# A change to a kernel

A Trainium2 kernel in raw Bass. Each change is traced through the code before it is run; then its result is given, and at the end why.

## The inputs

From the reference program:

~~~python
kernel_name = 'mk_gps_d2_gnn_r8_799b79'
~~~

The reference program's inputs, by name, type and shape:

~~~text
x: float32 [1250, 1024]
src: int32 [21250]
dst: int32 [21250]
L0_gnn_W: float32 [1024, 1024]
L0_gnn_b: float32 [1024]
L0_mix_Wq: float32 [1024, 1024]
L0_mix_bq: float32 [1024]
L0_mix_Wk: float32 [1024, 1024]
L0_mix_bk: float32 [1024]
L0_mix_Wv: float32 [1024, 1024]
L0_mix_bv: float32 [1024]
L0_mix_Wo: float32 [1024, 1024]
L0_mix_bo: float32 [1024]
L0_mix_projection: float32 [16, 256, 64]
L0_ffn_router_gate: float32 [1024, 8]
L0_ffn_gate_w: float32 [8, 1024, 512]
L0_ffn_up_w: float32 [8, 1024, 512]
L0_ffn_down_w: float32 [8, 512, 1024]
L1_gnn_W_self0: float32 [1024, 1024]
L1_gnn_W_neigh0: float32 [1024, 1024]
L1_gnn_b0: float32 [1024]
L1_gnn_W_self1: float32 [1024, 1024]
L1_gnn_W_neigh1: float32 [1024, 1024]
L1_gnn_b1: float32 [1024]
L1_mix_Wq: float32 [1024, 1024]
L1_mix_bq: float32 [1024]
L1_mix_Wk: float32 [1024, 1024]
L1_mix_bk: float32 [1024]
L1_mix_Wv: float32 [1024, 1024]
L1_mix_bv: float32 [1024]
L1_mix_Wo: float32 [1024, 1024]
L1_mix_bo: float32 [1024]
L1_mix_P: float32 [16, 64, 64]
L1_ffn_w12: float32 [8, 512, 1024]
L1_ffn_w3: float32 [8, 1024, 256]
L1_ffn_gate_w: float32 [8, 1024]
~~~

## The kernel

This version passes the check below. Parts that the changes do not touch are left out, as marked.

~~~python
from contextlib import ExitStack
import concourse.bass as bass
from concourse import mybir
F32 = mybir.dt.float32
F32R = mybir.dt.float32r
BF16 = mybir.dt.bfloat16
I32 = mybir.dt.int32
U32 = mybir.dt.uint32
ALU = mybir.AluOpType
ACT = mybir.ActivationFunctionType
AX = mybir.AxisListType.X
P = 128
T = 1250
D = 1024
R = 125
NT = T // R
NB = NT // 2
KD = D // P
HALF = 512
QC = 256
NQ = D // QC
# ... lines 22 to 25 left out
GROUPS = 168
# ... lines 27 to 29 left out
CH = [(0, 418), (418, 416), (834, 416)]
AC = 250
# ... lines 32 to 40 left out
FIXED = (E, 2 * T // 256 + 1)
NZERO = -(-(TABLE // P) // ZC)
EVEN = 112
# ... lines 44 to 49 stand in the diff
PTO = KVO + NH * 2 * P
B3 = PTO + KD * F0
ARENA = B3 + NT * D
class Arena:
    def __init__(self, buffers):
        self.buffers = buffers
    def __getitem__(self, index):
        parts, cols = index
        start, t = [x for x in self.buffers if x[0] <= cols.start][-1]
        return t[parts, cols.start - start:cols.stop - start]
class Chain:
    def __init__(self, eng, sem):
        self.eng, self.sem, self.n = eng, sem, 0
    def __call__(self, ins):
        ins.then_inc(self.sem, 1)
        self.n += 1
        return self.n
    def sync(self):
        self.eng.wait_ge(self.sem, self.n)
class Bank:
    def __init__(self, tensor, full, free, size=3):
        self.t, self.full, self.free, self.size, self.n = tensor, full, free, size, 0
    def take(self, pe):
        if self.n >= self.size:
            pe.wait_ge(self.free, self.n - self.size + 1)
        self.n += 1
        return self.t[:, (self.n - 1) % self.size, :]
    def read(self, eng):
        eng.wait_ge(self.full, self.n + 1)
        self.n += 1
        return self.t[:, (self.n - 1) % self.size, :]
# ... lines 81 to 86 left out
def build(nc, A, out):
    ctx = ExitStack()
    with ctx:
        def sb(name, shape, dt=F32):
            return ctx.enter_context(nc.sbuf_tensor(name, shape, dt))
        def sem(name):
            return ctx.enter_context(nc.semaphore(name))
        def dram(name, shape, dt=F32):
            return nc.dram_tensor(name, shape, dt).ap()
        with nc.sbuf_tensor("b1", [P, B2 - B1], F32) as b1, nc.sbuf_tensor("b2", [P, B3 - B2], F32) as b2:
            pass
        FR = Arena([(B1, sb("b1_split", [P, B2 - B1], F32R)), (B2, sb("b2_split", [P, B3 - B2], F32R))])
        F = Arena([(B1, b1), (B2, b2), (B3, sb("b3", [P, ARENA - B3]))])
# ... lines 100 to 103 left out
        RB = sb("RB", [P, 4, HALF])
# ... lines 105 to 115 left out
        bcol = sb("bcol", [P, 2, KD])
# ... lines 117 to 131 left out
        PV = ctx.enter_context(nc.psum_tensor("PV", [P, 3, HALF], F32))
        PS = ctx.enter_context(nc.psum_tensor("PS", [P, 3, HALF], F32))
        PA = ctx.enter_context(nc.psum_tensor("PA", [P, 2, HALF], F32))
        at_d = dram("at_d", [TABLE, 1])
        xn_d = dram("xn_d", [T, D])
        x2_d = dram("x2_d", [T + 4 * P, D])
        acc = [x2_d, out]
        wslot, spare = ecnt[:, 0:34], ecnt[:, 40:74]
        xm_d = dram("xm_d", [T, D])
# ... lines 141 to 146 stand in the diff
            return t[0:R, at:at + NT * D].rearrange("p (i d) -> p i d", d=D)
        def cols(at, t=F):
            return t[:, at:at + KD * T].rearrange("p (k t) -> p k t", t=T)
        def split_ring(g):
            first_q, after_q = mark["q_pieces"]
            at = (B1 if first_q <= g < after_q else KVO) + (g % 4) * 2 * PIECE
# ... lines 153 to 157 left out
        def row_pieces(at, order=by_quarter):
            return [cols(at)[:, 4 * kh:4 * kh + 4, i * R:(i + 1) * R]
                    for _, b in order for i in (2 * b, 2 * b + 1) for kh in range(2)]
# ... lines 161 to 164 left out
        def col_pieces(at):
            return [cols(at)[:, 2 * kq:2 * kq + 2, c * AC:(c + 1) * AC]
                    for q in range(NQ) for c in range(T // AC) for kq in range(4)]
        def pair(at, q, b):
            return rows(at)[:, 2 * b:2 * b + 2, q * QC:(q + 1) * QC]
# ... lines 170 to 174 left out
        PT = F[:, PTO:B3].rearrange("p (k f) -> p k f", f=F0)
        proj = [half[:, pr * 2 * F0:(pr + 1) * 2 * F0] for half in (F[:, PTO:B3], WHF[:, 1, 0:UNIT])
                for pr in range(KD // 2)]
        def q_feats(n):
            return RB[:, n % 6, :] if n % 6 < 4 else WHF[:, 1, UNIT + (n % 6 - 4) * HALF:UNIT + (n % 6 - 3) * HALF]
        def qf_bank(k):
            return PV[:, k, :] if k < 3 else PS[:, 2, :]
        def q_norm(step):
            return WHF[:, 1, UNIT + (2 + step % 2) * HALF:UNIT + (3 + step % 2) * HALF]
        def q_acc(step):
            return PA if step % 2 == 0 else PS[:, 0:2, :]
# ... lines 186 to 192 stand in the diff
        hot_tile = F[:, PTO + 3 * GROUPS:PTO + 3 * GROUPS + GROUPS * NT // 2].bitcast(BF16).rearrange(
            "p (g i) -> p g i", i=NT)
        def hot_row(m):
            at = m % 4 * HALF
            return rbf[:, at:at + HALF].bitcast(BF16).rearrange("p (g c) -> p g c", c=P)
        def deg_batches(j):
            return range(max(0, -(-(j - 8) // 3)), min(GROUPS // DEGS, -(-(j - 7) // 3))) if j >= 8 else range(0)
        v_heads = F[0:R, B1:B2].rearrange("p (n d) -> p n d", d=HD)
# ... lines 201 to 206 left out
        keyf, first, srcf, dstf, srcc = (F[:, PTO + a * GROUPS:PTO + (a + 1) * GROUPS] for a in range(5))
# ... lines 208 to 269 left out
        v_full, v_free = sem("v_full"), sem("v_free")
        s_full, s_free = sem("s_full"), sem("s_free")
# ... lines 272 to 280 left out
        rh_done, rl_done = sem("rh_done"), sem("rl_done")
        b_full = [sem(f"b_full{i}") for i in range(2)]
        x_in = [sem(f"x_in{i}") for i in range(5)]
# ... lines 284 to 289 stand in the diff
                                                         ("eidx_ready", "zero_ready", "table_zero", "scattered"))
        ln_var, ln_std, xn_ready = (sem(n) for n in ("ln_var", "ln_std", "xn_ready"))
        xn_st = [sem(f"xn_st{i}") for i in range(NB)]
# ... lines 293 to 298 left out
        kp_used, kv_free, qp_used, acc_free = (sem(n) for n in ("kp_used", "kv_free", "qp_used", "acc_free"))
# ... lines 300 to 308 left out
        sm_in, sm_exp = (sem(n) for n in ("sm_in", "sm_exp"))
# ... lines 310 to 318 left out
        xm_stored, xs_stored, xn_back, dinv_in, kvbd_ready = (
            sem(n) for n in ("xm_stored", "xs_stored", "xn_back", "dinv_in", "kvbd_ready"))
        eblk_ready = sem("eblk_ready")
        block = ctx.enter_context(nc.Block())
        mark = {"q_pieces": (0, 0)}
# ... lines 324 to 332 left out
        def _(pe):
# ... lines 334 to 353 left out
            def piece_used(mm, ends_bank):
                if ends_bank:
                    mm.then_inc(v_full, 1)
# ... lines 357 to 365 left out
            def turn_tile(row):
                for k0 in (0, 4):
# ... lines 368 to 371 left out
                    mm.then_inc(s_full, 1)
# ... lines 373 to 395 left out
            def linear_rows(name, bias=True, lead=None, between=None, order=by_quarter):
                mark[name] = v.n
                opened = {}
                for m, (q, b) in enumerate(order):
                    if lead is not None and m == 0:
                        lead(0)
                    if b == 0:
                        opened[q] = unit("split")
                    w = [h.rearrange("p (k n) -> p k n", k=KD) for h in unit_parts(opened[q])]
                    bank = two(v.take(pe))
                    for t in range(2):
                        for kh in range(2):
                            x = [h.rearrange("p (k t) -> p k t", k=4) for h in piece()]
                            for k in range(4):
                                mm = three(bank[0:R, t, :], [h[:, k, :] for h in x],
                                           [h[:, 4 * kh + k, :] for h in w],
                                           kh + k == 0, kh * 4 + k == KD - 1)
                            piece_used(mm, t + kh == 2)
                        if lead is not None and q + t == 0 and b + 1 < NB:
                            lead(b + 1)
                    if between:
                        between(m)
                    if b == NB - 1:
# ... lines 419 to 425 stand in the diff
                    for c in range(T // AC):
                        bank = v.take(pe)
                        for kq in range(4):
                            x = [h.rearrange("p (k t) -> p k t", k=2) for h in piece()]
                            for k2 in range(2):
                                k = 2 * kq + k2
                                for m in range(2):
                                    mm = three(bank[:, m * AC:(m + 1) * AC],
# ... lines 434 to 439 stand in the diff
            def either(product):
                before = (v.n, s.n), len(units), len(places), count["counts"][:]
                most = pe.value_load(dmax[0:1, 0:1], min_val=0, max_val=EDGES)
# ... lines 443 to 448 left out
            def neighbours_cols(parts, base, dt):
                for c in range(T // AC):
                    u = unit("counts")
                    at = count_rows(u).bitcast(dt)
                    for f in range(KD):
# ... lines 454 to 460 left out
                        mm.then_inc(v_full, 1)
                    u.end = (v_full, v.n)
            def row_tokens(layer):
# ... lines 464 to 471 left out
                mm.then_inc(v_full, 1)
# ... lines 473 to 477 left out
                mm.then_inc(v_full, 1)
# ... lines 479 to 600 left out
            for n in range(KD * NB + 1):
                if n < KD * NB:
                    pr, b = divmod(n, NB)
# ... lines 604 to 606 left out
                    for t in range(2):
                        i = 2 * b + t
                        for hh in range(2):
# ... lines 610 to 612 left out
                            if t == 1:
                                mm.then_inc(v_full, 1)
                if n >= 1:
                    m = n - 1
                    pr, b = divmod(m, NB)
                    pe.wait_ge(v_free, mark["kp"] + 2 * (m + 1))
                    if b == 0 and pr >= 2:
                        pe.wait_ge(kv_free, 2 * (pr - 1))
# ... lines 621 to 630 left out
                    mm.then_inc(kp_used, 1)
# ... lines 632 to 637 left out
            for n in range(KD * 3 + 1):
                if n < KD * 3:
                    pr, c = divmod(n, 3)
                    c0, cn = CH[c]
                    if n == KD // 2 * 3:
                        pe.wait_ge(pt_in, 48)
                    for f in range(2):
                        if n >= 1:
                            pe.wait_ge(qf_done, 4 * (n - 1) + 2 * (f + 1))
                        for hh in range(2):
                            head, at = slice(hh * HD, (hh + 1) * HD), hh * F0 + f * P
                            pe.matmul(qf_bank(2 * f + hh)[:, 0:cn], proj[pr][head, at:at + P],
                                      cols(B3)[head, pr, c0:c0 + cn], start=True, stop=True).then_inc(qf_full, 1)
                if n >= 1:
                    m = n - 1
                    pr, c = divmod(m, 3)
                    cn = CH[c][1]
# ... lines 655 to 685 left out
            def neighbours_rows(dt):
                for c in range(T // AC):
                    u = unit("counts")
                    at = count_rows(u).bitcast(dt)
                    for half in range(2):
                        for t in range(2):
                            bank = v.take(pe)
                            for j in range(NT):
                                if c + t == 0:
                                    pe.wait_ge(rl_done, NT * half + j + 1)
# ... lines 696 to 699 left out
                            mm.then_inc(v_full, 1)
                    u.end = (v_full, v.n)
                    if c >= 1:
                        turn_pair(0, c - 1)
                    if c >= 3:
                        turn_scores(0, c - 3)
                    if c >= 2:
                        route_pair(0, c - 2)
            pe.wait_ge(dmax_ready, 1)
            either(neighbours_rows)
            turn_scores(0, NB - 3)
            route_pair(0, NB - 2)
            turn_pair(0, NB - 1)
# ... lines 713 to 718 stand in the diff
                for g in range(3):
                    bank = v.take(pe)
                    for q in range(min(4, NT - 4 * g)):
                        mm = pe.transpose(bank[0:E, q * R:(q + 1) * R], gts[:, a, 4 * g + q, :], ident[0:R, 0:R])
                    mm.then_inc(v_full, 1)
            pe.matmul(v.take(pe)[0:R, 0:2 * NT * E], ones[0:R, 0:R],
                      rbf[0:R, 1024 + NT * E:1024 + 3 * NT * E], start=True, stop=True).then_inc(v_full, 1)
            pe.wait_ge(v_free, v.n)
            pe.wait_ge(s_free, s.n)
            for n in range(2 * NT):
                k, i = divmod(n, NT)
                if n >= 2:
                    pe.wait_ge(rank_used, rank_ops[n - 2])
                for c0 in range(0, T, HALF):
                    cn = min(HALF, T - c0)
                    for part in range(2):
# ... lines 735 to 785 stand in the diff
            mark["xl_ws0"] = count["piece"]
            either(lambda dt: neighbours_cols((rows(B2, FR), rows(B1, FR)), 2 * NT, dt))
            mark["agg1"] = v.n
            linear_rows("wn0", bias=False)
            def lead_h1(b):
                pe.wait_ge(res_used, 2 * NQ * NB + (NQ - 1) * NB + b + 1)
                for i in (2 * b, 2 * b + 1):
                    turn_tile(rows(B1)[:, i, :])
# ... lines 794 to 816 left out
            pe.matmul(bank[0:R, P:P + NT * E], ones[0:R, 0:R], osum, start=True, stop=True).then_inc(v_full, 1)
# ... lines 818 to 821 left out
        def _(sp):
            n_unit, n_bias = [0], [0]
            n_counts = [0, 0]
            def load(src, k=KD, lead=None):
                u = units[n_unit[0]]
                n_unit[0] += 1
                if u.stage >= 2:
                    sp.wait_ge(wl_done, 2 * (u.stage - 1))
                dst = WS[:, u.stage % 2, :]
                if lead:
# ... lines 832 to 834 left out
                sp.dma_start(dst, src).then_inc(ws_full[u.stage % 2], 16)
            def store_normed(layer, b):
                for i in (2 * b, 2 * b + 1):
# ... lines 838 to 843 stand in the diff
                    n_unit[0] += 1
                    sp.wait_ge(*places[u.place - 2].end)
                    spread(sp, WH[0:R, u.place % 2, 0:NT * AC].bitcast(F32).rearrange("p (j d) -> p j d", d=AC),
                           at_rows[:, :, c * AC:(c + 1) * AC], wc_full[u.place % 2])
                    if then:
                        then(c)
            def bias(vec, q):
                n = n_bias[0]
                n_bias[0] += 1
                if n >= 2:
                    sp.wait_ge(v_free, bias_end[n - 2])
                sp.dma_start(BI[:, n % 2, :], vec[q * QC:(q + 1) * QC].partition_broadcast(P))\
                  .then_inc(b_full[n % 2], 16)
            def square(w, q):
                load(w[:, q * QC:(q + 1) * QC].rearrange("(k p) n -> p k n", p=P))
            def linear(w, vec=None):
                for q in range(NQ):
                    square(w, q)
                    if vec is not None:
                        bias(vec, q)
# ... lines 864 to 869 left out
            for a, (col, name) in enumerate(((srcf, "src"), (dstf, "dst"))):
                sp.dma_start(col.bitcast(I32), A[name][0].rearrange("(p g) -> p g", p=P)).then_inc(edges_in, 16)
                sp.dma_start(keyt[:, 2 * P * a:2 * P * (a + 1)].bitcast(I32),
                             A[name][1].rearrange("(p g) -> p g", p=GROUPS // 2)).then_inc(edges_in, 16)
# ... lines 874 to 878 left out
            sp.dma_start(bcol[:, 0, :], A["L1_mix_bk"]).then_inc(small_in, 16)
            sp.dma_start(bcol[:, 1, :], A["L1_mix_bq"]).then_inc(small_in, 16)
            for q in range(NQ):
                square(A["L0_mix_Wk"], q)
                bias(A["L0_mix_bk"], q)
                if q == 2:
                    sp.wait_ge(eidx_ready, 2)
                    sp.dma_start(F[:, PTO:B3], A["L0_mix_projection"][:, 0:UNIT]).then_inc(pt_in, 16)
            for q in range(NQ):
                square(A["L0_mix_Wq"], q)
                bias(A["L0_mix_bq"], q)
                if q == 1:
                    sp.wait_ge(*places[2 * NQ - 1].end)
                    sp.dma_start(WHF[:, 1, 0:UNIT], A["L0_mix_projection"][:, UNIT:2 * UNIT]).then_inc(pt_in, 16)
            for q in range(NQ):
                square(A["L0_mix_Wo"], q)
                bias(A["L0_mix_bo"], q)
                if q == 1:
                    sp.wait_ge(*places[3 * NQ - 1].end)
                    sp.dma_start(WHF[:, 1, 0:UNIT], A["L0_mix_projection"][:, UNIT:2 * UNIT]).then_inc(pt_in, 16)
            for q in range(NQ):
                square(A["L0_gnn_W"], q)
                if q == 0:
                    sp.wait_ge(v_full, mark["wo0"] + 1)
                    sp.dma_start(deg_dst.bitcast(I32), A["dst"][0].rearrange("(p g) -> p g", p=P)).then_inc(ends_in, 16)
                    sp.dma_start(deg_src.bitcast(I32), A["src"][0].rearrange("(p g) -> p g", p=P)).then_inc(ends_in, 16)
            sp.wait_ge(deg_full, 1)
            sp.dma_start(gcn_b, A["L0_gnn_b"].partition_broadcast(P)).then_inc(gcn_b_in, 16)
            sp.wait_ge(scattered, 16 * GROUPS)
            counts(lambda c: store_normed(0, c - 2) if c >= 2 else None)
            gate_w, up_w, down_w = A["L0_ffn_gate_w"], A["L0_ffn_up_w"], A["L0_ffn_down_w"]
            square(gate_w[0], 0)
# ... lines 911 to 916 stand in the diff
                square(gate_w[e], 1)
                square(up_w[e], 1)
                if e + 1 < E:
                    square(gate_w[e + 1], 0)
                for m in range(2):
                    load(down_w[e][:, m * HALF:(m + 1) * HALF].rearrange("(k p) n -> p k n", p=P), 4)
            for q in range(NQ):
                if q == 2:
                    sp.wait_ge(rt_full, 1)
# ... lines 926 to 936 stand in the diff
                bias(A["L1_gnn_b0"], q)
                if q == 1:
                    sp.wait_ge(xl_done, mark["xl_wo1"])
                    for g in range(NB):
                        sp.wait_ge(xn_st[g], BOTH)
                    spread(sp, rows(B1), xn_d.rearrange("(i p) d -> p i d", p=R), xn_back)
            counts()
            linear(A["L1_gnn_W_neigh0"])
# ... lines 945 to 949 left out
            sp.wait_ge(eblk_ready, 1)
# ... lines 951 to 970 left out
        def _(pool):
# ... lines 972 to 1002 left out
            for c in range(-(-GROUPS // EQC)):
                if c < 2:
                    pool.wait_ge(v_full, mark["v0"] + (3, NB)[c])
# ... lines 1006 to 1021 left out
            for layer in range(2):
                blocks, tiles, r, _, _ = ffn_shape(layer)
                pool.wait_ge(scattered, 16 * GROUPS)
                if layer == 1:
                    pool.wait_ge(v_free, mark["weights", 0])
# ... lines 1027 to 1083 left out
        def _(act):
# ... lines 1085 to 1105 left out
            def hi_pieces(views, lead=None, extra=None, first=0, order=by_quarter):
                for j, src in list(enumerate(views))[first:]:
                    if lead and j == 0:
                        lead(0)
                    if unit_due(j, order):
                        next_unit()
                    hi_piece(src)
                    if lead and j % 4 == 3 and j // 4 + 1 < NB:
                        lead(j // 4 + 1)
                    if extra:
                        extra(j)
# ... lines 1117 to 1139 left out
            def linear_residual(at, src, lead=None, store=None, also=None, first=0, order=by_quarter,
                                then=()):
# ... lines 1142 to 1192 left out
            def experts(layer):
# ... lines 1194 to 1230 left out
                def results(b):
                    npiece = tiles * D // HALF
                    for p in range(npiece):
# ... lines 1234 to 1238 left out
                        half, t = divmod(p, tiles) if layer == 0 else (p % 2, p // 2)
# ... lines 1240 to 1290 left out
            for h in range(NH):
                if h % 2 == 0:
                    act.wait_ge(kp_used, NB * (h // 2 + 1))
                kvp = kv_acc(h // 2)[:, h % 2, 0:2 * P].rearrange("p (f c d) -> p f c d", f=2, c=2)
                dst = KV[:, h, :, :].rearrange("p f (c d) -> p f c d", c=2)
                if h % 2 == 0:
                    act.copy(dst, kvp).then_inc(kv_free, 1)
                else:
                    act.copy(dst[:, :, 1, :], kvp[:, :, 0, :]).then_inc(ac, 1)
                    act.copy(dst[:, :, 0, :], kvp[:, :, 1, :]).then_inc(kv_free, 1)
            head_pieces(NQ * NB)
            for n in range(KD * 3):
                cn = CH[n % 3][1]
                for k in range(4):
# ... lines 1305 to 1308 left out
                    act.activation(q_feats(4 * n + k)[:, 1:cn + 1], qf_bank(k)[:, 0:cn], ACT.Relu).then_inc(qf_done, 1)
# ... lines 1310 to 1333 left out
            scores_copied(0, NB - 2)
            routed_pair(0, NB - 1)
            scores_copied(0, NB - 1)
# ... lines 1337 to 1342 stand in the diff
            for g in range(NB):
                spread(act, rows(B3)[:, 2 * g:2 * g + 2, :],
                       x2_d[2 * g * R:2 * (g + 1) * R, :].rearrange("(t p) d -> p t d", p=R), x2_back[g])
            def lead_x2(b):
                if b and b + 1 < NB:
                    ln_sqrt(b + 1)
                store_xn(rows(B1), b, 2 * NT)
                turned_pair(b)
# ... lines 1351 to 1357 stand in the diff
                c0, cn = CH[c]
                act.copy(cols(B1)[:, pr, c0:c0 + cn], s.read(act)[:, 0:cn]).then_inc(s_free, 1)
                if m == 3 * KD - 3:
                    act.wait_ge(s_free, s.n)
                    for src in row_pieces(B1)[0:EARLY]:
# ... lines 1363 to 1367 left out
            def store_own(m):
                act.wait_ge(v_free, mark["ws0"] + m + 1)
# ... lines 1370 to 1382 left out
            act.wait_ge(v_free, mark["agg1"] - 4 * KD)
            for src in row_pieces(B3)[0:EARLY]:
                hi_piece(src)
            act.wait_ge(v_free, mark["agg1"])
# ... lines 1387 to 1395 left out
            act.wait_ge(v_free, mark["agg2"] - 4 * KD)
            for src in row_pieces(B3)[0:EARLY]:
                hi_piece(src)
            act.wait_ge(v_free, mark["agg2"])
# ... lines 1400 to 1416 left out
            act.wait_ge(sm_in, 2)
# ... lines 1418 to 1422 left out
        def _(ve):
# ... lines 1424 to 1440 left out
            def lo_piece(src):
                g = n_piece[0]
                n_piece[0] += 1
                hi, lo = (h.rearrange("p (k t) -> p k t", k=src.shape[1]) for h in split_ring(g))
                ve.wait_ge(xh_done, g + 1)
                ve.tensor_tensor(lo, src, hi.bitcast(F32), ALU.subtract).then_inc(xl_done, 1)
            def lo_pieces(views, evac, lead=None, after=None, first=0, order=by_quarter, then=()):
                for j, src in list(enumerate(views))[first:]:
                    if lead and j < NPIECE and j % 4 == 0:
                        lead(j // 4)
                    if unit_due(j, order):
                        next_unit()
                    lo_piece(src)
                    if evac and j >= 7 and j % 4 == 3:
                        evac((j - 7) // 4)
                    if after:
                        after(j)
                for src in then:
                    lo_piece(src)
                if evac:
                    evac(NQ * NB - 1)
            def bias(m):
                if m % NB == 0:
                    ve.wait_ge(b_full[n_bias[0] % 2], 16 * (n_bias[0] // 2 + 1))
                    n_bias[0] += 1
                return BI[0:R, (n_bias[0] - 1) % 2, :].unsqueeze(1).to_broadcast([R, 2, QC])
            def emptied(ins):
                ins.then_inc(v_free, 1)
            def bank2():
                return two(v.read(ve))[0:R, :, :]
# ... lines 1471 to 1502 left out
            def add_residual(at, with_bias, relu=False, order=by_quarter):
                def evac(m):
                    q, b = order[m]
                    o = pair(at, q, b)
                    piece = two(RB[0:R, m % 4, :])
                    n = NQ * NB * n_res[0] + m
                    if with_bias:
                        bi = bias(m)
                        emptied(ve.tensor_tensor(o, bank2(), bi, ALU.add))
                        ve.wait_ge(v_free, v.n)
                        ve.wait_ge(res_full[m % 4], BOTH * (n // 4 + 1))
                        ve.tensor_tensor(o, o, piece, ALU.add).then_inc(res_used, 1)
                    else:
                        ve.wait_ge(res_full[m % 4], BOTH * (n // 4 + 1))
                        emptied(ve.tensor_tensor(o, bank2(), piece, ALU.add))
                        ve.wait_ge(v_free, v.n)
                        if relu:
                            ve.tensor_scalar(o, o, 0.0, None, ALU.max).then_inc(res_used, 1)
                        else:
                            ve.nop().then_inc(res_used, 1)
# ... lines 1523 to 1526 left out
            def split_rows(scale=None):
                for half in range(2):
                    hc = slice(half * HALF, (half + 1) * HALF)
                    for i in range(NT):
                        n_rows[0] += 1
                        ve.wait_ge(rh_done, n_rows[0])
                        if scale is None:
                            ins = ve.tensor_tensor(rows(B1, FR)[:, i, hc], rows(B1)[:, i, hc],
                                                   rows(B2, FR)[:, i, hc].bitcast(F32), ALU.subtract)
                        else:
                            ins = ve.scalar_tensor_tensor(out=rows(B1, FR)[:, i, hc], in0=rows(B1)[:, i, hc],
# ... lines 1538 to 1553 left out
                d(ve.tensor_tensor(bounds, wide(small["slot"], w + 1), each(tile0[layer][0:R, :], 2 * NT), ALU.is_ge))
# ... lines 1555 to 1558 left out
                d(ve.scalar_tensor_tensor(out=row, in0=tile, scalar=-float(r), in1=small["slot"],
                                          op0=ALU.mult, op1=ALU.add))
# ... lines 1561 to 1581 left out
            def experts(layer):
# ... lines 1583 to 1620 left out
                def results(b):
                    npiece = tiles * D // HALF
                    for p in range(npiece):
# ... lines 1624 to 1626 left out
                        if j % 2 == 0:
                            half, t = divmod(p, tiles) if layer == 0 else (p % 2, p // 2)
# ... lines 1629 to 1678 left out
            def edges(j):
# ... lines 1680 to 1693 left out
                for m in range(edge_batches(j), edge_batches(j + 1)):
# ... lines 1695 to 1702 left out
                    for q in range(4):
                        g = 4 * m + q
                        ins = ve.scalar_tensor_tensor(out=eqs[:, q, :],
# ... lines 1706 to 1712 left out
            def evac_v(m):
                bi = bias(m)
# ... lines 1715 to 1728 left out
            def heads_bias(g):
                n = g % (NQ * NB)
                bi = bias(n)
# ... lines 1732 to 1769 left out
            def attend(step):
                pr, c = divmod(step, 3)
                c0, cn = CH[c]
# ... lines 1773 to 1852 left out
            for c in range(T // AC):
                next_unit()
                for half in range(2):
                    hc = slice(half * HALF, (half + 1) * HALF)
                    for i in (2 * c, 2 * c + 1):
# ... lines 1858 to 1861 left out
                        ve.wait_ge(v_free, v.n)
# ... lines 1863 to 1872 left out
            pr = sm("pr", NT * E, 608).rearrange("p (i e) -> p i e", e=E)
# ... lines 1874 to 1877 left out
            ve.tensor_tensor(lg, lg, z.unsqueeze(2).to_broadcast([R, NT, E]), ALU.subtract).then_inc(sm_in, 1)
# ... lines 1879 to 1901 left out
            ve.tensor_tensor(gts[:, 0, :, :], gts[:, 0, :, :], pr, ALU.add).then_inc(gates_ready, 1)
# ... lines 1903 to 1917 left out
            ve.wait_ge(v_free, v.n)
# ... lines 1919 to 1940 left out
            slot = sm("slot", 2 * NT, 224).rearrange("p (k i) -> p k i", k=2)
# ... lines 1942 to 1958 left out
            def lead_x2(b):
                if b and b + 1 < NB:
                    ln_x2(b + 1)
            def evac_v1(m):
                q, b = divmod(m, NB)
                if q == 0:
                    ve.wait_ge(xn_st[b], BOTH)
                bi = bias(m)
# ... lines 1967 to 2004 stand in the diff
            residual_done()
            def evac_own(m):
                if m >= 4:
                    ve.wait_ge(hs_st[m % 4], BOTH * (m // 4))
                bi = bias(m)
                emptied(ve.tensor_tensor(two(RB[0:R, m % 4, :]), bank2(), bi, ALU.add))
            lo_pieces(row_pieces(B2), evac_own, first=3)
# ... lines 2012 to 2045 left out
            ve.tensor_tensor(d2, mx[:, :, 1], mx[:, :, 0], ALU.subtract).then_inc(sm_in, 1)
# ... lines 2047 to 2069 left out
            ve.wait_ge(v_free, v.n)
# ... lines 2071 to 2101 left out
            slot = sm("slot", 2 * NT, 224).rearrange("p (k i) -> p k i", k=2)
# ... lines 2103 to 2118 left out
def _layout(name, a, np):
# ... lines 2120 to 2128 left out
    if name == "L1_mix_P":
        o = np.zeros((2, HD, KD, 2, HD), a.dtype)
        for h in range(2):
            o[h, :, :, h, :] = a.reshape(KD, 2, HD, HD)[:, h].transpose(2, 0, 1)
# ... lines 2133 to 2139 stand in the diff
    return a
def kernel(**inputs):
    import numpy as np
# ... lines 2143 to 2154 left out
~~~

## The check

Each version is built for the chip and then run in the instruction-level simulator with its race detector on. The run must end, and the outputs must be finite and agree with the reference within bounds. A version can fail by a data race, a semaphore race, a deadlock, NaN or inf, wrong values, a read of memory that it has not written, or a refusal by the build. The simulator fills memory that was never written with NaN and refuses most reads of bytes that still belong to an earlier tile. The race detector takes semaphore waits and drains, with what follows from them, as order. Queue order serves between TensorE's matmuls and transposes, except in the row-tile case below; on another engine it does not order a compute instruction's write after an earlier compute instruction's read, whatever the distance. It also counts as data races, when nothing orders them, two engines on one PSUM bank and 32-partition quadrant, reads included; two matmuls from different row tiles of one tiling mode into one bank and quadrant; and two Pool instructions in which different Q7 cores both read or both write the same 16 partitions, the cores being counted from each operand's start partition. A wait on an engine's compute instruction covers its earlier compute instructions. Most reads of SBUF or PSUM bytes last written under another tensor's name are refused, padding included.

## Change 1, to the kernel above

~~~diff
--- before.py
+++ after.py
@@ -44,6 +44,8 @@
 BOTH = 32
 EARLY = 4
 YRING = 8
+JRING = 4
+JOINED = 2 * 2 * KD
 B1 = 0
 B2 = B1 + 161 * 64
 KVO = B2 + NT * D
@@ -141,6 +143,8 @@
         xs_d = dram("xs_d", [T, D])
         hs_d = dram("hs_d", [T, D])
         key_d = dram("key_d", [GROUPS, P])
+        pw_d = [dram("pw_d0", [D, D]), dram("pw_d1", [D, D])]
+        pb_d = dram("pb_d", [1, D])
         deg_d = dram("deg_d", [1, T])
         rbf = RB[:, :, :].rearrange("p a b -> p (a b)")
         def rows(at, t=F):
@@ -186,7 +190,12 @@
         def kv_acc(pr):
             return PA if pr % 2 == 0 else PS[:, 0:2, :]
         kvbd = PT[:, :, P:2 * P]
-        pbd = PT[:, :, 0:P]
+        pbd = F[:, B1 + KD * D:B1 + KD * D + D].rearrange("p (k c) -> p k c", c=P)
+        pb_row = F[0:1, B1 + (KD + 1) * D:B1 + (KD + 2) * D]
+        def natural(j):
+            return F[:, B1 + j % KD * D:B1 + (j % KD + 1) * D]
+        def joined_stage(j):
+            return F[:, KVO + j % JRING * D:KVO + (j % JRING + 1) * D]
         gcn_b = F[:, PTO:PTO + D]
         degs = F[:, PTO:PTO + T]
         deg_dst, deg_src, deg_tile = (F[:, PTO + a * GROUPS:PTO + (a + 1) * GROUPS] for a in range(3))
@@ -284,6 +293,10 @@
         edges_in, small_in, pt_in, gate_in, rg1_in = (sem(n) for n in
                                                       ("edges_in", "small_in", "pt_in", "gate_in", "rg1_in"))
         gcn_b_in, p1_in = sem("gcn_b_in"), sem("p1_in")
+        nat_in = [sem(f"nat_in{i}") for i in range(KD)]
+        jw_full, jw_copied, pb_st = sem("jw_full"), sem("jw_copied"), sem("pb_st")
+        jw_st = [sem(f"jw_st{i}") for i in range(JRING)]
+        kr_done = sem("kr_done")
         consts = sem("consts")
         key_ready = sem("key_ready")
         eidx_ready, zero_ready, table_zero, scattered = (sem(n) for n in
@@ -419,7 +432,33 @@
                         opened[q].end = (v_full, v.n)
                         if bias:
                             bias_end.append(v.n)
-            def linear_cols():
+            def joined(n):
+                j, half = divmod(n, 2)
+                pr = j % KD
+                if n == 0:
+                    pe.wait_ge(p1_in, 16)
+                if half == 0:
+                    pe.wait_ge(nat_in[pr], 16 * (j // KD + 1))
+                if n >= 2:
+                    pe.wait_ge(jw_copied, n - 1)
+                for k in range(4):
+                    mm = pe.matmul(PA[:, half, k * P:(k + 1) * P],
+                                   natural(j)[:, (4 * half + k) * P:(4 * half + k + 1) * P], pbd[:, pr, :],
+                                   start=True, stop=True)
+                mm.then_inc(jw_full, 1)
+            def joined_biases():
+                pe.wait_ge(small_in, 32)
+                for half in range(2):
+                    pe.wait_ge(jw_copied, JOINED - 1 + half)
+                    for q in range(4):
+                        mm = pe.matmul(PA[0:1, half, q * P:(q + 1) * P], bcol[:, 0, 4 * half + q:4 * half + q + 1],
+                                       pbd[:, 4 * half + q, :], start=True, stop=True)
+                    mm.then_inc(jw_full, 1)
+                pe.wait_ge(jw_copied, JOINED + 1)
+                for pr in range(KD):
+                    mm = pe.matmul(PA[:, 0, 2 * pr:2 * pr + 2], pbd[:, pr, :], bcol[:, :, pr], start=True, stop=True)
+                mm.then_inc(jw_full, 1)
+            def linear_cols(between):
                 for q in range(NQ):
                     u = unit("split")
                     w = [h.rearrange("p (k n) -> p k n", k=KD) for h in unit_parts(u)]
@@ -434,6 +473,7 @@
                                                [h[:, k, m * P:(m + 1) * P] for h in w], [h[:, k2, :] for h in x],
                                                k + m == 0, k == KD - 1, skip_group_check=True)
                             piece_used(mm, kq == 3)
+                        between(q * (T // AC) + c)
                     u.end = (v_full, v.n)
             def count_rows(u):
                 return WH[0:R, u.place % 2, 0:NT * AC].rearrange("p (j d) -> p j d", d=AC)
@@ -713,6 +753,9 @@
             turn_scores(0, NB - 2)
             route_pair(0, NB - 1)
             turn_scores(0, NB - 1)
+            pe.wait_ge(sm_in, 1)
+            for n in range(6):
+                joined(n)
             pe.wait_ge(gates_ready, 1)
             gts = rbf[0:R, 1024:1024 + 3 * NT * E].rearrange("p (a i e) -> p a i e", a=3, e=E)
             for a in range(3):
@@ -735,51 +778,47 @@
                         mm = pe.matmul(choice_gates(n)[0:R, c0:c0 + cn], gatesT[:, 2 + k, i * R:(i + 1) * R],
                                        gatesT[:, part, c0:c0 + cn], start=(part == 0), stop=(part == 1))
                 mm.then_inc(rank_full, 1)
+                if n % 10 != 9:
+                    joined(6 + n - n // 10)
             pe.wait_ge(rank_used, rank_ops[2 * NT - 1])
+            for n in range(24, JOINED):
+                joined(n)
+            joined_biases()
             row_tokens(0)
+            pe.wait_ge(jw_copied, JOINED + 3)
             experts(0)
             linear_rows("v1", lead=lambda b: lead_norm(b, 2 * NT, rows(B1)))
-            pe.wait_ge(small_in, 32)
-            linear_cols()
-            pe.wait_ge(v_free, v.n)
-            pe.wait_ge(p1_in, 16)
-            mark["kp1"] = v.n
-            for n in range(2 * NT + 2):
-                if n < 2 * NT:
-                    i, half = divmod(n, 2)
-                    bank = v.take(pe)
-                    for q in range(4):
-                        pr = 4 * half + q
-                        mm = pe.matmul(bank[0:R, q * P:(q + 1) * P], cols(B3)[:, pr, i * R:(i + 1) * R],
-                                       pbd[:, pr, :], start=True, stop=True)
-                    mm.then_inc(v_full, 1)
-                if n >= 2:
-                    m = n - 2
-                    i, half = divmod(m, 2)
-                    pe.wait_ge(v_free, mark["kp1"] + m + 1)
-                    for q in range(4):
-                        pr = 4 * half + q
-                        mm = pe.matmul(PA[:, half, q * P:(q + 1) * P], RB[0:R, m % 4, q * P:(q + 1) * P],
-                                       rows(B1)[:, i, pr * P:(pr + 1) * P], start=(i == 0 and q == 0),
-                                       stop=(i == NT - 1), skip_group_check=True)
+            def key_products(pairs, b):
+                for i in (2 * b, 2 * b + 1):
+                    for pr in pairs:
+                        mm = pe.matmul(PA[:, pr // 4, pr % 4 * P:(pr % 4 + 1) * P],
+                                       rows(B3)[:, i, pr * P:(pr + 1) * P], rows(B1)[:, i, pr * P:(pr + 1) * P],
+                                       start=(i == 0 and pr % 4 == 0), stop=(i == NT - 1), skip_group_check=True)
+                return mm
+            def quarter_before(n):
+                q, b = divmod(n, NB)
+                if q:
+                    if n == NB:
+                        pe.wait_ge(v_free, mark["k1"])
+                    pe.wait_ge(kr_done, (q - 1) * NB + b + 1)
+                    key_products((2 * q - 2, 2 * q - 1), b)
+            linear_rows("k1", between=quarter_before)
+            def last_quarter(n):
+                if n == 0:
+                    pe.wait_ge(kr_done, NQ * NB)
+                    for b in range(NB):
+                        mm = key_products((KD - 2, KD - 1), b)
                     mm.then_inc(kp_used, 1)
-            linear_cols()
-            pe.wait_ge(v_free, v.n)
+            mark["q1"] = v.n
+            linear_cols(last_quarter)
             pe.wait_ge(kvbd_ready, NH)
-            mark["qp1"] = v.n
-            for n in range(3 * KD + 2):
-                if n < 3 * KD:
-                    pr, c = divmod(n, 3)
-                    c0, cn = CH[c]
-                    pe.matmul(v.take(pe)[:, 0:cn], pbd[:, pr, :], cols(B3)[:, pr, c0:c0 + cn],
-                              start=True, stop=True).then_inc(v_full, 1)
-                if n >= 2:
-                    m = n - 2
-                    pr, c = divmod(m, 3)
-                    pe.wait_ge(v_free, mark["qp1"] + m + 1)
-                    pe.matmul(s.take(pe)[:, 0:CH[c][1]], kvbd[:, pr, :], RB[:, m % 4, 0:CH[c][1]],
-                              start=True, stop=True).then_inc(s_full, 1)
-            mark["qp1_s"] = s.n
+            for n in range(3 * KD):
+                pr, c = divmod(n, 3)
+                c0, cn = CH[c]
+                if c == 0 and pr % 2 == 0:
+                    pe.wait_ge(v_free, mark["q1"] + (pr // 2 + 1) * (T // AC))
+                pe.matmul(s.take(pe)[:, 0:cn], kvbd[:, pr, :], cols(B3)[:, pr, c0:c0 + cn],
+                          start=True, stop=True).then_inc(s_full, 1)
             linear_rows("wo1")
             mark["xl_wo1"] = count["piece"]
             linear_rows("ws0")
@@ -838,6 +877,20 @@
                     sp.wait_ge(xn_ready, (1 + 2 * layer) * NT + i + 1)
                     spread(sp, xn_d[i * R:(i + 1) * R, :], xn_tile(layer, i), xn_rt[b])
                     spread(sp, acc[layer][i * R:(i + 1) * R, :], rows((B3, B1)[layer])[:, i, :], acc_init[layer])
+                    if layer == 0 and i < KD:
+                        sp.dma_start(natural(i), A["L1_mix_Wk"][i * P:(i + 1) * P, :]).then_inc(nat_in[i], 16)
+                if layer == 0 and b == NB - 1:
+                    sp.dma_start(pbd, A["L1_mix_P"]).then_inc(p1_in, 16)
+            def store_joined():
+                for j in range(2 * KD):
+                    sp.wait_ge(jw_copied, 2 * (j + 1))
+                    pr = j % KD
+                    sp.dma_start(pw_d[j // KD][:, pr * P:(pr + 1) * P].rearrange("(k p) c -> p k c", p=P),
+                                 joined_stage(j).rearrange("p (k c) -> p k c", c=P)).then_inc(jw_st[j % JRING], 16)
+                    if j < KD:
+                        sp.dma_start(natural(j), A["L1_mix_Wq"][j * P:(j + 1) * P, :]).then_inc(nat_in[j], 16)
+                sp.wait_ge(jw_copied, JOINED + 2)
+                sp.dma_start(pb_d, pb_row).then_inc(pb_st, 16)
             def counts(then=None):
                 for c in range(T // AC):
                     u = units[n_unit[0]]
@@ -911,6 +964,7 @@
             square(up_w[0], 0)
             store_normed(0, NB - 2)
             store_normed(0, NB - 1)
+            store_joined()
             for e in range(E):
                 if e:
                     square(up_w[e], 0)
@@ -926,11 +980,13 @@
                     sp.wait_ge(x2_back[0], BOTH)
                     sp.dma_start(gate_sb[:, :, :], A["L1_ffn_gate_w"].rearrange("(k p) e -> p k e", p=P))\
                       .then_inc(rg1_in, 16)
-                    sp.dma_start(pbd, A["L1_mix_P"]).then_inc(p1_in, 16)
                 square(A["L1_mix_Wv"], q)
                 bias(A["L1_mix_bv"], q)
-            linear(A["L1_mix_Wk"])
-            linear(A["L1_mix_Wq"])
+            for slot in range(JRING):
+                sp.wait_ge(jw_st[slot], 16 * (2 * KD // JRING))
+            sp.wait_ge(pb_st, 16)
+            linear(pw_d[0], pb_d[0, :])
+            linear(pw_d[1])
             linear(A["L1_mix_Wo"], A["L1_mix_bo"])
             for q in range(NQ):
                 square(A["L1_gnn_W_self0"], q)
@@ -1337,6 +1393,20 @@
             pe_ = rbf[0:R, 512:512 + NT * E]
             act.wait_ge(sm_in, 1)
             act.activation(pe_, pe_, ACT.Exp).then_inc(sm_exp, 1)
+            for n in range(JOINED):
+                j, half = divmod(n, 2)
+                act.wait_ge(jw_full, n + 1)
+                if half == 0 and j >= JRING:
+                    act.wait_ge(jw_st[j % JRING], 16 * (j // JRING))
+                act.copy(joined_stage(j)[:, half * HALF:(half + 1) * HALF], PA[:, half, :]).then_inc(jw_copied, 1)
+            for half in range(2):
+                act.wait_ge(jw_full, JOINED + half + 1)
+                act.copy(pb_row[:, half * HALF:(half + 1) * HALF], PA[0:1, half, :]).then_inc(jw_copied, 1)
+            act.wait_ge(jw_full, JOINED + 3)
+            act.copy(bcol[:, 1, :], PA[:, 0, 1:2 * KD:2]).then_inc(jw_copied, 1)
+            for slot in range(JRING):
+                act.wait_ge(jw_st[slot], 16 * (2 * KD // JRING))
+            act.wait_ge(pb_st, 16)
             experts(0)
             for q in range(YRING):
                 act.wait_ge(y_st[q], 16 * (E * 4 // YRING))
@@ -1351,7 +1421,7 @@
             ln_sqrt(0)
             ln_sqrt(1)
             hi_pieces(row_pieces(B2), lead=lead_x2)
-            hi_pieces(col_pieces(B2))
+            hi_pieces(row_pieces(B2))
             hi_pieces(col_pieces(B2))
             for m in range(3 * KD):
                 pr, c = divmod(m, 3)
@@ -1967,38 +2037,38 @@
                 emptied(ve.tensor_tensor(pair(B1, q, b), bank2(), bi, ALU.add))
             ln_x2(0)
             ln_x2(1)
-            lo_pieces(row_pieces(B2), evac_v1, lead=lead_x2, then=col_pieces(B2)[0:3])
-            ve.wait_ge(small_in, 32)
-            def heads_cols(which):
-                def evac(m):
-                    q, c = divmod(m, T // AC)
-                    emptied(ve.tensor_tensor(cols(B3)[:, 2 * q:2 * q + 2, c * AC:(c + 1) * AC],
-                                             v.read(ve)[:, 0:2 * AC].rearrange("p (m t) -> p m t", m=2),
-                                             bcol[:, which, 2 * q:2 * q + 2].unsqueeze(2).to_broadcast([P, 2, AC]),
-                                             ALU.add))
-                return evac
-            lo_pieces(col_pieces(B2), heads_cols(0), first=3)
+            lo_pieces(row_pieces(B2), evac_v1, lead=lead_x2, then=row_pieces(B2)[0:3])
+            ve.wait_ge(jw_copied, JOINED + 3)
             d(ve.memset(kvbd, 0.0))
-            for n in range(2 * NT):
-                if n >= 4:
-                    ve.wait_ge(kp_used, KD * NB + n - 3)
-                emptied(ve.tensor_scalar(RB[0:R, n % 4, :], v.read(ve)[0:R, :], 0.0, 0.125, ALU.max, ALU.mult))
-            for src in col_pieces(B2)[0:4]:
-                lo_piece(src)
-            ve.wait_ge(kp_used, KD * NB + 2 * NT)
-            d.sync()
-            for half in range(2):
-                for q in range(4):
-                    for hh in range(2):
-                        b = slice(64 * hh, 64 * hh + 64)
-                        ve.tensor_copy(kvbd[b, 4 * half + q, 64 * hh:64 * hh + 64],
-                                       PA[b, half, q * P + 64 * hh:q * P + 64 * hh + 64]).then_inc(kvbd_ready, 1)
-            lo_pieces(col_pieces(B2), heads_cols(1), first=4)
-            for n in range(3 * KD):
-                cn = CH[n % 3][1]
-                if n >= 4:
-                    ve.wait_ge(s_full, mark["qp1_s"] - 3 * KD + n - 3)
-                emptied(ve.tensor_scalar(RB[:, n % 4, 0:cn], v.read(ve)[:, 0:cn], 0.0, 0.125, ALU.max, ALU.mult))
+            def evac_k1(m):
+                o = pair(B3, *divmod(m, NB))
+                bi = bias(m)
+                emptied(ve.tensor_tensor(o, bank2(), bi, ALU.add))
+                ve.wait_ge(v_free, v.n)
+                ve.tensor_scalar(o, o, 0.0, None, ALU.max).then_inc(kr_done, 1)
+            def evac_q1(m):
+                q, c = divmod(m, T // AC)
+                if m == 0:
+                    ve.wait_ge(kp_used, KD * NB + 1)
+                    d.sync()
+                bank = v.read(ve)
+                for a in range(2):
+                    ins = ve.tensor_scalar(cols(B3)[:, 2 * q + a, c * AC:(c + 1) * AC], bank[:, a * AC:(a + 1) * AC],
+                                           bcol[:, 1, 2 * q + a:2 * q + a + 1], 0.0, ALU.add, ALU.max)
+                    if a:
+                        emptied(ins)
+                    else:
+                        d(ins)
+                if m == 0:
+                    for half in range(2):
+                        for q in range(4):
+                            for hh in range(2):
+                                b = slice(64 * hh, 64 * hh + 64)
+                                ve.tensor_scalar(kvbd[b, 4 * half + q, 64 * hh:64 * hh + 64],
+                                                 PA[b, half, q * P + 64 * hh:q * P + 64 * hh + 64],
+                                                 1.0 / 64.0, None, ALU.mult).then_inc(kvbd_ready, 1)
+            lo_pieces(row_pieces(B2), evac_k1, first=3, then=col_pieces(B2)[0:3])
+            lo_pieces(col_pieces(B2), evac_q1, first=3)
             for src in row_pieces(B1)[0:EARLY]:
                 lo_piece(src)
             lo_pieces(row_pieces(B1), add_residual(B3, True), first=EARLY, then=row_pieces(B2)[0:3])
@@ -2133,7 +2203,7 @@
         return o.reshape(P, KD, P)
     if name in ("L1_mix_bk", "L1_mix_bq"):
         return a.reshape(KD, P).T
-    if name in ("L1_mix_Wq", "L1_mix_Wk", "L1_mix_Wv", "L1_mix_Wo", "L1_ffn_gate_w"):
+    if name in ("L1_mix_Wv", "L1_mix_Wo", "L1_ffn_gate_w"):
         return a.T
     if name in ("L1_ffn_w12", "L1_ffn_w3"):
         return a.transpose(0, 2, 1)
~~~

### Trace

1. Hunks in order.
 - Constants: `JRING = 4`, `JOINED = 2 * 2 * KD` = 32.
 - DRAM `pw_d` (two of [1024, 1024]) and `pb_d` [1, 1024].
 - `pbd` moves from `PT` to `F` columns B1+8192..9216; `pb_row` takes 9216..10240; `natural(j)` takes B1 + j%8*1024; `joined_stage(j)` takes KVO + j%4*1024.
 - New semaphores: `nat_in[8]`, `jw_full`, `jw_copied`, `pb_st`, `jw_st[4]`, `kr_done`.
 - PE: `joined`, `joined_biases`, and `linear_cols(between)`.
 - PE: joined calls woven after the softmax and into the rank loop.
 - PE: layer-1 key and query products rewritten on PA, `rows(B3)` and `kvbd`.
 - SP: `store_normed` loads Wk pieces and P; `store_joined` is added; later loads come from `pw_d`.
 - ACT: evacuates the joined products; `row_pieces(B2)` replaces one `col_pieces`.
 - DVE: `evac_k1`, `evac_q1`, and the 1/64 factor in kvbd.
 - Layout: Wq and Wk are no longer transposed.

2. Spaces. B1 = 0 and B2 = 161*64 = 10304. The last new column in B1 is 10240, so `natural`, `pbd` and `pb_row` fit in the tensor "b1". KVO = 10304 + 10240 = 20544; four stages end at 24640. With HD = 64 and D = 1024, NH is 16, so PTO = 20544 + 4096 = 24640, and the ring ends exactly there. No slice crosses a buffer of the `Arena`. The SBUF tensors do not grow.

3. Count of joined products. The first batch is n = 0..5. In the rank loop, n runs over 0..19 and skips 9 and 19: n = 0 gives `joined(6)`, n = 8 gives 14, n = 10 gives 6+10-1 = 15, n = 18 gives 23. The tail is 24..31. All 32 occur once, in order. The bias halves make `jw_full` 33 and 34, and the column bias makes 35. ACT consumes 32 + 2 + 1, leaving `jw_copied` at 35 = JOINED + 3, the value that PE and DVE wait for.

4. PA between PE and ACT. `joined(n)` waits `jw_copied >= n - 1`, so copy n-2 of the same bank is finished before the bank is rewritten. The bias half 0 waits 31 (copy 30, bank 0) and half 1 waits 32 (copy 31, bank 1). The last product waits 33, which covers copy 32 of bank 0. Opposite banks are used at any one time. ACT may read PSUM and write SBUF, so the operands are legal.

5. Staging ring. ACT waits `jw_st[j%4] >= 16*(j//4)` before reuse; j = 4 needs 16 and j = 15 needs 48. SP stores after `jw_copied >= 2*(j+1)`. Each slot has its own semaphore and one DMA in flight, so a count of 16 means that the data has landed. Wq into `natural(j)` follows `jw_copied >= 2*(j+1)`, and those copies follow both halves of product j, so the PE reads are finished. Some of the ring's earlier users lie in lines left out. This part closes on the printed waits.

6. First load of `natural(i)`. The lines are `sp.wait_ge(xn_ready, (1 + 2 * layer) * NT + i + 1)`, two `spread` stores, then `sp.dma_start(natural(i), A["L1_mix_Wk"][i * P:(i + 1) * P, :]).then_inc(nat_in[i], 16)`. For i = 0 the destination is columns 0..1024 of "b1" on 128 partitions, which takes in all the bytes of `rows(B1)[:, 0, :]`. Question: is anything still reading them then?

7. Content of B1 at that time. `split_rows` writes `rows(B1, FR)[:, i, hc]` as the low part, with the high part in `rows(B2, FR)`. In `neighbours_rows`, PE waits `rl_done, NT * half + j + 1` when c + t == 0. It then runs `for c in range(T // AC)`, `for half`, `for t`, `for j in range(NT)`. Every c therefore goes over all ten source tiles j, tile 0 included. The matmul lines themselves (696-699) are left out. The wait on the low split, and the sister call `neighbours_cols((rows(B2, FR), rows(B1, FR)), ...)`, show the operand pair. So low tile 0 is needed again at c = 1, 2, 3 and 4.

8. Time of the load against those reads. SP runs `counts(lambda c: store_normed(0, c - 2) if c >= 2 else None)`. In `counts`, the body at c = 2 issues the count load and then calls `then(2)`, which is `store_normed(0, 0)`. That waits `xn_ready` 11 and 12 and issues the Wk loads to `natural(0)` and `natural(1)`. Only afterwards does SP go to c = 3 and issue the count block that PE needs there. So those two weight loads are issued before PE can begin c = 3, on every schedule.

9. Is there a hidden guard? A late `xn_ready` cannot help: were value 11 to depend on c = 4, SP would never issue counts 3 and 4, and the passing kernel would hang. PE also calls `turn_pair(0, c - 1)` at c = 1, in step with pair 0 being ready early. The hunk shows `store_normed` whole, with no wait on `v_full` or on the end of the last count unit. `xn_ready` 11 stands for tile 0 normalised, which covers aggregation c = 0 and not c = 3 or 4.

10. Middle trip and last trip. At c = 3, tiles 2 and 3 are overwritten in the same way before count 4 is issued; at c = 4, tiles 4 and 5 follow on `xn_ready` 15 and 16, with PE's c = 4 reads unordered against them unless pair 2's readiness covers them, which it does not. Tiles 6 and 7 and `pbd` wait for pairs 3 and 4; pair 4 needs c = 4 evacuated, so `pbd` at 8192 is safe. Only the early `natural` loads are exposed.

11. Consequence. PE's reads of "b1_split" tile 0 in c = 2..4 and the DMA write to "b1" have no semaphore between them. Nothing makes SP wait for those reads before it issues the load, and nothing makes PE wait on `nat_in[0]` until `joined`. PE would also read Wk values as the low part of the messages, under another tensor's name.

12. Remaining places. Layer-1 key products: `key_products` for quarter q-1 wait `kr_done` (q-1)*5+b+1, which follows the DVE relu on B3. The kvbd copies wait `kp_used` KD*NB+1, raised after the last key product. The scale 1/64 equals 0.125 squared and stands for the two removed factors, since relu commutes with a positive scale. `evac_q1` overwrites B3 only after that same wait. The `pw_d` reads wait for every `jw_st` at 64 and for `pb_st`.

13. Weighing. The new layer-1 arithmetic and the PA hand-off look sound. The load of Wk into B1 while PE still aggregates layer 0 is unordered on every schedule. The detector should meet the unordered DMA write and PE read there; a refusal over the other tensor's name at the same bytes is the second candidate, and wrong values come only after. A data race is forecast.

Verdict before the run: it fails with a data race (chance of passing: 12 in 100).

### Result

The version failed with a data race.

~~~text
RaceCondition: Single-core race (core 0)
WRITE(b1) without proper synchronization with prior op READ(b1_split) which is PE instruction #6079, but this WRITE is only synchronized with PE instructions through #6057. The current op is SDMA packets on HWDGE queue of SP (qSPDynamicHW) engines 0,1,2,3,4,5,6,7,8,9,10,11,12,13,14,15 (#69 on engine 0).
Prior Instruction I-7067 :  PE Matmult out=[dt.float32@PV_set+1024:[[1536, 125], [1, 512]]] in=[dt.float32r@b1_split_set:[[10304, 125], [1, 512]], dt.float32r@WH_set+4221:[[8192, 125], [1, 125]]] start_tensor_calc=False stop_tensor_calc=False tile_size=(128, 128) tile_position=(0, 0) 
Current Instruction I-29579 :  SP DMACopy out=[dt.float32@b1_set:[[10304, 128], [1, 1024]]] in=[dt.float32@in_L1_mix_Wk_set:[[1024, 128], [1, 1024]]] queue=qSPDynamicHW mode=Copy oob_is_err=True cce_op=AluOpType.bypass single_packet=False ant_dge_precooked=True  update:S[nat_in0]+=16
~~~

## Trying a fix

Step 8 found it: the DMA of `A["L1_mix_Wk"]` into "b1" (I-29579, `nat_in0`) is unordered after PE's "b1_split" read #6079; its waits reach only #6057. The eight loads need tile 9's `xn_ready` 20, which follows all aggregation reads; `pbd` already waits there.

~~~diff
--- before.py
+++ after.py
@@ -878,7 +878,7 @@
                     spread(sp, xn_d[i * R:(i + 1) * R, :], xn_tile(layer, i), xn_rt[b])
                     spread(sp, acc[layer][i * R:(i + 1) * R, :], rows((B3, B1)[layer])[:, i, :], acc_init[layer])
-                    if layer == 0 and i < KD:
-                        sp.dma_start(natural(i), A["L1_mix_Wk"][i * P:(i + 1) * P, :]).then_inc(nat_in[i], 16)
                 if layer == 0 and b == NB - 1:
+                    for j in range(KD):
+                        sp.dma_start(natural(j), A["L1_mix_Wk"][j * P:(j + 1) * P, :]).then_inc(nat_in[j], 16)
                     sp.dma_start(pbd, A["L1_mix_P"]).then_inc(p1_in, 16)
             def store_joined():
~~~

The wait for `xn_ready` 20 needs tile 9 aggregated, hence PE's last c = 4 matmul, so all eight writes to "b1" follow the reads. Each `nat_in` still gets 16 once for Wk. No new deadlock is expected: `joined(0)` already waits for `p1_in`, issued at the same place. The remaining risk is a second fault in the new layer-1 path or in left-out users of B1, KVO or PA, which the race hid. Chance of passing: 66 in 100.

The patched version passed the check.

The run confirms the order: with all eight loads behind `xn_ready` 20, the race is gone and no second fault shows; the patched version was not run on a chip. It cures the fault. "The eight loads need tile 9's `xn_ready` 20" is too strong: for these reads a wait for the end of the last count unit, placed after SP's last count load, would serve too. That `xn_ready` 20 follows the last c = 4 matmul rests on left-out lines that raise it; the run agrees. Given up is the overlap of the Wk loads with the aggregation, which was the fault.

## Why change 1 failed

The deciding rule, from the Trainium skill's overview, is that engines are ordered only by semaphores. Before the change, no printed load wrote B1 during the aggregation: Wk went through the staging buffers, so `store_normed` needed only its own tile to be ready. A chip would be harmed: nothing stops the DMA from replacing low parts with Wk before c = 3 and c = 4 read them (not run).

The trace in hindsight. The forecast was right, and steps 6 to 8 decided it. Step 10 is false in "Only the early `natural` loads are exposed": `natural(6)` and `natural(7)` belong to pair 3, wait for `xn_ready` 17 and 18, and by the printed waits are unordered against the c = 4 reads too, so all eight loads are exposed. Step 11 is too narrow in "in c = 2..4": at c = 2, SP has waited only for the end of the c = 0 count unit and for tile 0's readiness, so c = 1 is exposed as well, and the reported read likely lies there. Step 7 inferred the operands from left-out lines; the message confirms `b1_split` and `WH`. The second candidate in step 13, the refusal over names, was not what came first, and the patched version did not meet it. Step 1 is loose in "after the softmax": the first joined products wait for `sm_in` 1, which is raised before the `Exp`.

To carry over. When a load is moved into a buffer that a loop over output blocks rereads in full, check that the load's wait covers the loop's last trip; readiness of one output block covers only the trips up to its own.
